# A change to a kernel

A Trainium2 kernel in raw Bass. Each change is traced through the code before it is run; then its result is given, and at the end why.

## The inputs

From the reference program:

~~~python
kernel_name = 'mk_early_fusion_d1_tok_img1024_r4_b38cc3'
~~~

The reference program's inputs, by name, type and shape:

~~~text
x: float32 [64, 3, 64, 64]
txt: float32 [64, 128, 256]
L0_tok_W: float32 [256, 768]
L0_tok_b: float32 [256]
L0_tok_pos_emb: float32 [16, 256]
L0_attn_log_dt: float32 [256, 1]
L0_attn_inv_w_real: float32 [256, 16]
L0_attn_w_imaginary: float32 [256, 16]
L0_attn_B: float32 [256, 16, 2]
L0_attn_P: float32 [1, 256, 16, 2]
L0_attn_C: float32 [256, 16, 2]
L0_attn_D: float32 [256]
L0_ffn_attention_mask: float32 [4, 1, 1024, 1024]
L0_ffn_position_ids: int32 [4, 1024]
L0_ffn_router_w: float32 [256, 1]
L0_ffn_router_b: float32 [1]
L0_ffn_wq: float32 [256, 256]
L0_ffn_wk: float32 [256, 256]
L0_ffn_wv: float32 [256, 256]
L0_ffn_wo: float32 [256, 256]
L0_ffn_w1: float32 [256, 1024]
L0_ffn_w2: float32 [1024, 256]
L0_ffn_ln1: float32 [256]
L0_ffn_ln2: float32 [256]
~~~

## The kernel

This version passes the check below. Parts that the changes do not touch are left out, as marked.

~~~python
from contextlib import ExitStack
import numpy as np
import concourse.bass as bass
from concourse import mybir
F32 = mybir.dt.float32
F16 = mybir.dt.float16
BF16 = mybir.dt.bfloat16
I32 = mybir.dt.int32
U32 = mybir.dt.uint32
ALU = mybir.AluOpType
ACT = mybir.ActivationFunctionType
AX = mybir.AxisListType.X
P = 128
S = 64
TOK = 144
D = 256
POS = TOK // 2
CH = 8
NCH = POS // CH
KC = 768 // P
FR = S // 2 + 1
HG = 8
HF = D // HG
TCH = 16
NT = D // TCH
TRING = 3
UCH = 64
NU = D // UCH
QT = 4
NB = S // QT
GRP = 8
NGRP = D // GRP
CSLOT = 2
SIL = 3
KSEL = int(0.125 * TOK) - 1
SLOT = 32
HD = 16
FF = 1024
FC = FF // P
SG = 4
SQ = S // SG
NC = SQ * KSEL
NQ = S // 4
NBB = 4
LN_EPS = 1e-5
RMS_EPS = 1e-6
T_PEAK = 1024.0
X_GAIN = 64.0
NEG = -3.0e38
SKIP_ROW = 30000.0
PI_LOW = 3.1415925
TWO_PI = (6.28125, 0.0019350051879882812, float(2 * np.pi - 6.28125 - 0.0019350051879882812))
ORDER = [1, 2, 3, 0, 4, 5, 6, 7, 8]
def gemm_plan():
    plan = [("cs", s, i) for s in range(SG) for i in range(2)] + [("u", s, i) for s in range(SG) for i in range(2)]
    plan += [("mask", 0, 0)]
    def project(s):
        return ([("xt", s, i) for i in range(4)] + [(w, s, h) for h in range(2) for w in ("q", "qr", "k", "kr")]
                + [("v", s, i) for i in range(4)])
    def mlp(s):
        return ([("x2t", s, i) for i in range(4)] + [("h", s, i) for i in range(FC)] + [("y", s, i) for i in range(2)]
                + [("yt", s, i) for i in range(4)])
# ... lines 63 to 70 left out
BY_ACT = ("cs", "xt", "v", "x2t", "h")
def build(nc, a, out):
    with ExitStack() as ctx:
        def sb(name, shape, dt=F32):
            return ctx.enter_context(nc.sbuf_tensor(name, shape, dt))
        def sem(name):
            return ctx.enter_context(nc.semaphore(name))
        ctx.enter_context(nc.allow_non_contiguous_dma(reason="short rows of the kernel and of constants"))
        h1_rows = nc.dram_tensor("h1_rows", [S * TOK, D], F32, kind="Internal").ap()
        h0 = sb("h0", [P, POS, D])
        work = sb("work", [P, 24576])
        wbuf = sb("wbuf", [P, 20 * D])
        wsm = wbuf[:, 0:12 * D].rearrange("p (w c d) -> p w c d", w=6, c=2)
        w2 = wbuf[:, 12 * D:20 * D].rearrange("p (f d) -> p f d", f=FC)
# ... lines 85 to 87 left out
        vec = sb("vec", [P, 8, POS])
# ... lines 89 to 94 left out
        rwb = sb("rwb", [P, D])
        w1f = w1[:, :, :].rearrange("p a b -> p (a b)")
        V_S, V_D, V_Q, V_W, V_R, V_B, V_A, V_Z = range(8)
        wf = work[:, :]
        hn = wf[:, 0:18432].bitcast(F16).rearrange("p (c l j d) -> p c l j d", c=NCH, l=2, j=CH)
        hn32 = wf[:, 0:18432].rearrange("p (c j d) -> p c j d", c=NCH, j=CH)
        toep = wf[:, 18432:24576].bitcast(F16).rearrange("p (r t l c) -> p r t l c", r=TRING, t=P, l=2)
        stage = wbuf[:, 0:16 * D].bitcast(F16).rearrange("p (b x c) -> p b x c", b=UCH // TCH, c=TCH)
        img = wf[:, 18432:24576].rearrange("p (k n q) -> p k n q", k=KC, n=CH)
        wT = wsm[:, 0:3].rearrange("p a b d -> p (a b d)").rearrange("p (k d) -> p k d", k=KC)
        brow = wsm[:, 3, 0]
        posb = w2
        t32_even = w1f.rearrange("p (j d) -> p j d", j=CH)
        def sil(n):
            return w1f[:, (n % SIL) * GRP * POS:(n % SIL + 1) * GRP * POS]
        late = h0[:, 5 * CH:POS].rearrange("p j d -> p (j d)")
        rhsA = late[:, 0:2048].rearrange("p (f c e) -> p f c e", f=HF, c=8)
        rhsB = late[:, 2048:4096].rearrange("p (f c e) -> p f c e", f=HF, c=8)
        NE = HF * FR
# ... lines 114 to 122 left out
        gs = wf[:, 4096:8192].rearrange("p (q d) -> p q d", q=NQ)
        xT = wf[:, 8192:9216].rearrange("p (c n) -> p c n", c=2)
        hnr = wf[:, 9216:9728].rearrange("p (b d) -> p b d", b=2)
        hnr2 = wf[:, 9728:10240].rearrange("p (b d) -> p b d", b=2)
        tab = wf[:, 8192:10240].rearrange("p (k b f n) -> p k b f n", k=2, b=NBB, f=2)
# ... lines 128 to 130 left out
        cs = wf[:, 12896:15072].rearrange("p (f n) -> p f n", f=2)
# ... lines 132 to 136 left out
        x1 = wf[:, 22496:24544].rearrange("p (b q d) -> p b q d", b=2, q=4)
        am = wf[:, 22496:23648].rearrange("p (k b n) -> p k b n", k=2, b=NBB)
        tk = wf[0:S, 4096:8192].rearrange("p (x n) -> p x n", n=256)
        rp = wf[:, 4096:8192].rearrange("p (x n) -> p x n", n=256)
        dg = wf[0:S, 19424:19968].bitcast(BF16).rearrange("p (t i) -> p t i", t=S)
        ones_b = wf[0:S, 19968:20032].bitcast(BF16)
        hT = h0[:, 0:9].rearrange("p j d -> p (j d)")[:, 0:FC * NC].rearrange("p (f n) -> p f n", f=FC)
# ... lines 144 to 147 left out
        def col(name, n=1):
            if name not in cols:
                cols[name] = sum(w for _, w in cols.values()), n
            o, w = cols[name]
            assert o + w <= 32
            return small[:, o:o + w]
# ... lines 154 to 169 left out
        ssq2 = s4v[:, 7, 16:32]
# ... lines 171 to 173 left out
        posi = small[:, 192:200].bitcast(I32)
        invf = small[:, 200:216]
        base = s4in[0:S].rearrange("p a b -> p (a b)")[:, 0:TOK]
        c_c, c_s, c_e = s4c[:, 0:FR], s4c[:, FR:2 * FR], s4c[:, 2 * FR:]
        psum = ctx.enter_context(nc.psum_tensor("psum", [P, 8, 512], F32))
        names = """const s4in rope img pos khl act_s4 dve x rhs q g k am amt amb emb embv var std nrm t32 hi lo
            tz conv built tba tbv sil addv addp wload w1load wready mload var3 std3 rows w72 wmov idx idxp idxr ind seldg oh
            tabf tabs tab tokload rvar rstd g1 ssq rms1 rms1r gemm evv eva qk sc pin pexp pt pv ot x1 ssq2 rms2 rms2r
            hrow h2row fin outc outd mbank h1out poolw""".split()
        s = {n: sem("s_" + n) for n in names}
# ... lines 184 to 187 left out
        use_of = {u: n for n, u in enumerate(plan)}
        emptied = []
# ... lines 190 to 197 left out
        def later_builds(n):
            m = 2 * NB + 2 * (n - 4)
            return (m, m + 1) if 2 * NB <= m < NU * NB else ()
        def unit_kept(eng, u):
            for by in ("tba", "tbv"):
                count = max([c for b, c in toep_emptied[:(u + 1) * NB] if b == by] + [0])
                if count:
                    eng.wait_ge(s[by], count)
        def placed(eng, n):
            eng.wait_ge(s_toep[n % TRING], 32 * (n // TRING + 1))
        def keep_toep(eng, copy, m):
            u, k = divmod(m, NB)
            if u >= 2 and k < 2:
                for n in range(4 * (u - 2) + 1, 4 * (u - 2) + 4):
                    placed(eng, n)
            eng.wait_ge(s["built"], m + 1)
            h = slice(64 * (u % 2), 64 * (u % 2) + 64)
            copy(stage[h, :, k * 2 * QT:(k + 1) * 2 * QT, :].rearrange("p b x c -> p x b c"),
                 psum[h, 4 + m % 4, :].rearrange("p (x b c) -> p x b c", b=UCH // TCH, c=TCH)).then_inc(s[toep_emptied[m][0]], 1)
        def bank(u):
            return psum[:, 4 + use_of[u] % 4, :]
        def pos_of(c):
            return slice(c * CH, c * CH + CH)
        def t32(n):
            return t32_even if n % 2 == 0 else hn32[:, ORDER[-1]]
        def row1(x, n):
            return x.rearrange("p (o d) -> p o d", o=1).to_broadcast([x.shape[0], n, x.shape[1]])
        def col1(x, n):
            return x.rearrange("p (f o) -> p f o", o=1).to_broadcast([x.shape[0], x.shape[1], n])
        def add_group(eng, n):
            x = h0[:, :, n * GRP:(n + 1) * GRP]
            return eng.tensor_tensor(x, x, sil(n).rearrange("p (c j) -> p j c", c=GRP), ALU.add)
        block = ctx.enter_context(nc.Block())
        @block.sync
        def _(sp):
# ... lines 233 to 241 left out
            def text(c):
                for g in range(2):
                    lo = (c - 1) * CH + 64 * g
                    sp.dma_start(h0[64 * g:64 * g + 64, pos_of(c), :], a["txt"][:, lo:lo + CH, :]).then_inc(s_txt[c], 16)
# ... lines 246 to 248 left out
            for g in range(2):
                sp.dma_start(posb[64 * g:64 * g + 64, :, :],
                             a["pos_emb"][g * 8:g * 8 + 8, :].rearrange("(o n) d -> o n d", o=1).to_broadcast([64, 8, D])
                             ).then_inc(s["pos"], 16)
            sp.dma_start(brow, a["b"].rearrange("(o d) -> o d", o=1).to_broadcast([P, D])).then_inc(s["pos"], 16)
            for c in range(2, 5):
                text(c)
            sp.wait_ge(s["khl"], 1)
            for c in range(5, 9):
                text(c)
            sp.wait_ge(s["tz"], 2)
            for n in range(NT):
                u, k = divmod(n, UCH // TCH)
                if k == 0:
                    unit_kept(sp, u)
                if n >= TRING:
                    sp.wait_ge(s["conv"], TCH // GRP * (n - TRING + 1))
                for g in range(2):
                    h = slice(64 * (u % 2), 64 * (u % 2) + 64)
# ... lines 268 to 270 left out
                placed(sp, n)
            for i, w in ((0, "wq"), (1, "wk"), (4, "wv"), (5, "wo")):
                sp.dma_start(wsm[:, i], a[w].rearrange("(c p) d -> p c d", p=P)).then_inc(s["wload"], 16)
            sp.dma_start(w2, a["w2"].rearrange("(c p) d -> p c d", p=P)).then_inc(s["wload"], 16)
            sp.wait_ge(s["built"], NU * NB)
            sp.dma_start(base, a["base"]).then_inc(s["tokload"], 16)
            sp.wait_ge(s["addv"], NGRP // 2)
            sp.wait_ge(s["addp"], NGRP // 2)
            rows = h1_rows.rearrange("(s t) d -> s t d", t=TOK)
            for g in range(2):
                sp.dma_start(rows[:, 8 * g:8 * g + 8, :], h0[64 * g:64 * g + 64, 0:8, :]).then_inc(s["h1out"], 16)
                sp.dma_start(rows[:, 16 + 64 * g:80 + 64 * g, :], h0[64 * g:64 * g + 64, 8:POS, :]).then_inc(s["h1out"], 16)
            sp.dma_start(w1[:, :, :], a["w1"].rearrange("(c p) f -> p c f", p=P)).then_inc(s["w1load"], 16)
            sp.dma_start(am[:, 0], a["mask"][:, 0:P, :].rearrange("b j n -> j b n")).then_inc(s["mload"], 16)
            sp.dma_start(am[0:TOK - P, 1], a["mask"][:, P:TOK, :].rearrange("b j n -> j b n")).then_inc(s["mload"], 16)
            for c in range(NCH):
                sp.wait_ge(s["outc"], c + 1)
                for g in range(2):
                    lo = 8 * g if c == 0 else 16 + 64 * g + (c - 1) * CH
                    sp.dma_start(out[:, lo:lo + CH, :], h0[64 * g:64 * g + 64, pos_of(c), :]).then_inc(s["outd"], 16)
            sp.wait_ge(s["outd"], 32 * NCH)
        @block.tensor
        def _(pe):
# ... lines 294 to 301 left out
            def embed(j):
                if j >= 2:
                    pe.wait_ge(s["embv"], j - 1)
                for k in range(KC):
                    ins = mm(psum[:, j % 2, 0:D], img[:, k, j, :], wT[:, k, :], start=(k == 0), stop=(k == KC - 1))
                ins.then_inc(s["emb"], 1)
# ... lines 308 to 322 left out
            def build(m):
                if m >= 4:
                    by, count = toep_emptied[m - 4]
                    pe.wait_ge(s[by], count)
                u, k = divmod(m, NB)
                for i in range(QT):
                    t = k * QT + i
                    ins = mm(psum[64 * (u % 2):64 * (u % 2) + 64, 4 + m % 4, i * 2 * UCH:(i + 1) * 2 * UCH],
                             pick[:, S - 1 - t:2 * S - 1 - t], kp[:, :, u * UCH:(u + 1) * UCH], start=True, stop=True)
                ins.then_inc(s["built"], 1)
# ... lines 333 to 370 left out
            def begin(u):
                n = use_of[u]
                if n >= 4:
                    by, count = emptied[n - 4]
                    pe.wait_ge(s["eva"] if by else s["evv"], count)
                return bank(u)
# ... lines 377 to 441 left out
            def attend(g):
                pe.wait_ge(s["pt"], g + 1)
                pe.wait_ge(s["eva"], emptied[use_of[("v", g, 3)]][1])
                for q in range(4):
                    for h in range(2):
                        for b in range(4):
                            for r in range(4):
                                ins = mm(psum[32 * r:32 * r + 32, b, (2 * q + h) * 34:(2 * q + h) * 34 + 34],
                                         vv[32 * b:32 * b + KSEL, g % 2, q, h * P + 32 * r:h * P + 32 * r + 32],
                                         prT[32 * b:32 * b + KSEL, q, r, 2 * h:2 * h + 2, 0:KSEL], start=True, stop=True)
                ins.then_inc(s["pv"], 1)
            def merge(g):
                pe.wait_ge(s["ot"], g + 1)
                for i in range(4):
                    o = begin(("o", g, i))
                    for h in range(2):
                        ins = mm(o[:, 0:D], oT[:, i, h].rearrange("p b i -> p (b i)"), wsm[:, 5, h, :],
                                 start=(h == 0), stop=(h == 1))
                    ins.then_inc(s["gemm"], 1)
            def mlp(g):
                for i in range(4):
                    o = begin(("x2t", g, i))
                    pe.wait_ge(s["h2row"], 4 * g + i + 1)
                    for c in range(2):
                        ins = pe.transpose(o[:, c * P:(c + 1) * P], hnr2[:, i % 2, c * P:(c + 1) * P], ident[:, :])
                    ins.then_inc(s["gemm"], 1)
                pe.wait_ge(s["eva"], emptied[use_of[("x2t", g, 3)]][1])
                if g == 0:
                    pe.wait_ge(s["wready"], 2)
                for f in range(FC):
                    o = begin(("h", g, f))
                    for c in range(2):
                        x = x2T[:, c, :].rearrange("p (t i) -> p t i", i=SLOT)[:, :, 0:KSEL]
                        ins = mm(o[:, 0:NC], w1[:, c, f * P:(f + 1) * P], x, start=(c == 0), stop=(c == 1))
                    ins.then_inc(s["gemm"], 1)
                for h in range(2):
                    o = begin(("y", g, h))
                    for f in range(FC):
                        if h == 0:
                            pe.wait_ge(s["eva"], emptied[use_of[("h", g, f)]][1])
                        ins = mm(o[:, 0:NC], w2[:, f, h * P:(h + 1) * P], hT[:, f, :], start=(f == 0), stop=(f == FC - 1))
                    ins.then_inc(s["gemm"], 1)
                pe.wait_ge(s["evv"], emptied[use_of[("y", g, 1)]][1])
                for i in range(4):
                    o = begin(("yt", g, i))
                    for h in range(2):
                        ins = pe.transpose(o[:, h * P:(h + 1) * P], yT[:, h, 4 * i:4 * i + 4, :].rearrange("p t i -> p (t i)"),
                                           ident[:, :])
                    ins.then_inc(s["gemm"], 1)
# ... lines 491 to 501 left out
        def _(act):
            fn = act.activation
            act.wait_ge(s["s4in"], 32)
            fn(s4v[:, 0, :], s4in[:, 0, :], ACT.Exp).then_inc(s["act_s4"], 1)
            fn(s4v[:, 1, :], s4in[:, 1, :], ACT.Exp).then_inc(s["act_s4"], 1)
            for n, c in enumerate(ORDER):
                act.wait_ge(s["var"], n + 1)
                fn(vec[:, V_D, pos_of(c)], vec[:, V_Q, pos_of(c)], ACT.Sqrt, bias=eps_ln, scale=1.0 / D).then_inc(s["std"], 1)
                act.wait_ge(s["nrm"], n + 1)
                if n == NCH - 1:
                    act.wait_ge(s["lo"], n)
# ... lines 513 to 515 left out
                ins.then_inc(s["hi"], 1)
                for m in range(6 * (n - 3), min(6 * (n - 2), 2 * NB)) if n >= 3 else ():
                    keep_toep(act, act.copy, m)
            act.wait_ge(s["lo"], NCH)
            for n in range(NGRP):
                act.wait_ge(s["conv"], n + 1)
                if n >= SIL:
                    act.wait_ge(s["addv"] if (n - SIL) % 2 == 0 else s["addp"], (n - SIL) // 2 + 1)
                k = 2 * (n % CSLOT)
                fn(sil(n).rearrange("p (b x) -> p b x", b=2), psum[:, k:k + 2, 0:4 * POS], ACT.Silu, scale=yscale
                   ).then_inc(s["sil"], 1)
                for m in later_builds(n)[0:1]:
                    keep_toep(act, act.copy, m)
            act.wait_ge(s["var3"], 1)
            fn(vec[:, V_D, :], vec[:, V_Q, :], ACT.Sqrt, bias=eps_ln, scale=1.0 / D).then_inc(s["std3"], 1)
            act.wait_ge(s["tabf"], 1)
            fn(rp[:, 4:5, 0:P], rp[:, 2:3, 0:P], ACT.Sin).then_inc(s["tabs"], 1)
            fn(rp[:, 5:6, 0:P], rp[:, 3:4, 0:P], ACT.Sin).then_inc(s["tabs"], 1)
            for g in range(SG):
                q4 = slice(4 * g, 4 * g + 4)
                act.wait_ge(s["rvar"], g + 1)
                fn(sd[:, q4], sq_[:, q4], ACT.Sqrt, bias=eps_ln, scale=1.0 / D).then_inc(s["rstd"], 1)
                act.wait_ge(s["rows"], g + 1)
                for q in range(4 * g, 4 * g + 4):
                    fn(gs[:, q], h1s[:, q], ACT.Identity, bias=nb[:, q:q + 1], scale=rr[:, q:q + 1]).then_inc(s["g1"], 1)
                    act.wait_ge(s["g1"], q + 1)
                    if q >= 2:
                        act.wait_ge(s["ssq"], q - 1)
                    fn(tmp[:, q % 2, 0:D], gs[:, q], ACT.Square, accum_out=ssq[:, q:q + 1]).then_inc(s["ssq"], 1)
                act.wait_ge(s["ssq"], 4 * g + 4)
                fn(rms1[:, q4], ssq[:, q4], ACT.Sqrt, bias=eps_rms, scale=1.0 / D).then_inc(s["rms1"], 1)
            def empty(u, dst, src, func=ACT.Copy):
                act.wait_ge(s["gemm"], use_of[u] + 1)
                fn(dst, src, func).then_inc(s["eva"], 1)
            for g in range(SG):
                for i in range(2):
                    empty(("cs", g, i), cs[:, i, g * NC:(g + 1) * NC], bank(("cs", g, i))[:, 0:NC])
            def project(g):
                act.wait_ge(s["rms1r"], g + 1)
                for i in range(4):
                    q = 4 * g + i
                    if q < 2:
                        act.wait_ge(s["ssq"], NQ)
                        act.wait_ge(s["eva"], emptied[use_of[("cs", SG - 1, 1)]][1])
                    else:
                        act.wait_ge(s["gemm"], use_of[("xt", (q - 2) // 4, (q - 2) % 4)] + 1)
                    fn(hnr[:, i % 2], gs[:, q], ACT.Identity, scale=r1[:, q:q + 1]).then_inc(s["hrow"], 1)
                    if i >= 1:
                        turn(g, i - 1)
# ... lines 565 to 569 left out
            def turn(g, i):
                if g >= 1:
                    act.wait_ge(s["gemm"], use_of[("v", g - 1, 3)] + 1)
                empty(("xt", g, i), xT[:, :, i * P:(i + 1) * P], bank(("xt", g, i))[:, 0:2 * P].rearrange("p (c n) -> p c n", c=2))
            def mlp(g):
                for i in range(4):
                    act.wait_ge(s["evv"], emptied[use_of[("o", g, i)]][1])
                    if g or i >= 2:
                        act.wait_ge(s["gemm"], use_of[("x2t", *divmod(4 * g + i - 2, 4))] + 1)
                    else:
                        act.wait_ge(s["eva"], emptied[use_of[("cs", SG - 1, 1)]][1])
                    fn(hnr2[:, i % 2], x1[:, g % 2, i], ACT.Square, accum_out=ssq2[:, 4 * g + i:4 * g + i + 1]).then_inc(s["ssq2"], 1)
                    act.wait_ge(s["ssq2"], 4 * g + i + 1)
                    fn(rms2[:, 4 * g + i:4 * g + i + 1], ssq2[:, 4 * g + i:4 * g + i + 1], ACT.Sqrt, bias=eps_rms,
                       scale=1.0 / D).then_inc(s["rms2"], 1)
                    act.wait_ge(s["rms2r"], 4 * g + i + 1)
                    fn(hnr2[:, i % 2], x1[:, g % 2, i], ACT.Identity, scale=rr2[:, 4 * g + i:4 * g + i + 1]).then_inc(s["h2row"], 1)
                    if g >= 1:
                        act.wait_ge(s["gemm"], use_of[("h", g - 1, FC - 1)] + 1)
                    else:
                        act.wait_ge(s["outd"], 32 * NCH)
                    empty(("x2t", g, i), x2T[:, :, i * P:(i + 1) * P],
                          bank(("x2t", g, i))[:, 0:2 * P].rearrange("p (c n) -> p c n", c=2))
                for f in range(FC):
                    if g >= 1:
                        act.wait_ge(s["gemm"], use_of[("y", g - 1, 1)] + 1)
                    empty(("h", g, f), hT[:, f, :], bank(("h", g, f))[:, 0:NC], ACT.Gelu_apprx_tanh)
            def exps(g):
                act.wait_ge(s["pin"], g + 1)
                p3 = pr.rearrange("p q r c i -> p (q r c) i")[:, :, 0:KSEL]
                fn(p3, p3, ACT.Exp).then_inc(s["pexp"], 1)
            project(0)
            for g in range(SG):
# ... lines 603 to 609 left out
        def _(v):
            done = [0]
            TT = v.tensor_tensor
            def link(ins):
                done[0] += 1
                ins.then_inc(s["dve"], 1)
                v.wait_ge(s["dve"], done[0])
            def moments(dst_s, dst_d, dst_q, x):
                TT(dst_s, x[:, :, 1], x[:, :, 4], ALU.add)
                TT(dst_q, x[:, :, 2], x[:, :, 5], ALU.add)
                link(TT(dst_d, x[:, :, 1], x[:, :, 4], ALU.subtract))
                link(v.scalar_tensor_tensor(dst_d, dst_d, D / 4.0, dst_d, ALU.mult, ALU.mult))
                return TT(dst_q, dst_q, dst_d, ALU.add)
# ... lines 623 to 661 left out
            def kernel_spectrum():
                v.wait_ge(s["q"], 1)
                link(v.tensor_copy(late[0:FR, 0:2048], psum[0:FR, 4:8, :].rearrange("p b x -> p (b x)")))
                v.wait_ge(s["const"], 128)
                q = [qs[:, i] for i in range(8)]
                g = [gt[:, i] for i in range(8)]
                c = dft[:, 2 * S:2 * S + 1]
                TT(g[0], q[1], q[2], ALU.mult)
                TT(g[1], q[5], q[6], ALU.mult)
                TT(g[2], q[1], q[6], ALU.mult)
                link(TT(g[3], q[5], q[2], ALU.mult))
                TT(g[0], g[0], g[1], ALU.subtract)
                link(TT(g[2], g[2], g[3], ALU.add))
                v.tensor_scalar(g[0], g[0], c, None, ALU.mult)
                v.tensor_scalar(g[2], g[2], c, None, ALU.mult)
                v.tensor_scalar(g[4], q[3], c, 1.0, ALU.mult, ALU.add)
                link(v.tensor_scalar(g[5], q[7], c, None, ALU.mult))
                TT(g[6], g[4], g[4], ALU.mult)
                link(TT(g[7], g[5], g[5], ALU.mult))
                link(TT(g[6], g[6], g[7], ALU.add))
                link(v.reciprocal(g[6], g[6]))
                TT(g[1], g[0], g[4], ALU.mult)
                TT(g[3], g[2], g[5], ALU.mult)
                TT(g[7], g[2], g[4], ALU.mult)
                link(TT(g[0], g[0], g[5], ALU.mult))
                TT(g[1], g[1], g[3], ALU.add)
                link(TT(g[7], g[7], g[0], ALU.subtract))
                TT(g[1], g[1], g[6], ALU.mult)
                link(TT(g[7], g[7], g[6], ALU.mult))
                TT(g[0], q[0], g[1], ALU.subtract)
                link(TT(g[2], q[4], g[7], ALU.subtract))
                v.sem_inc(s["g"], 1)
            def kernel_parts():
                v.wait_ge(s["k"], 1)
                link(v.tensor_copy(ksb, psum[0:S, 2, 0:D]))
                link(v.tensor_scalar(kneg, ksb, -1.0, None, ALU.mult))
                link(TT(kneg, kneg, ksb, ALU.max))
                v.reduce_max(am64[0:S], kneg, AX).then_inc(s["am"], 1)
                v.wait_ge(s["amt"], 1)
                link(v.reduce_max(am1[0:1], psum[0:1, 3, 0:S], AX))
                v.tensor_scalar(am1[0:1], am1[0:1], 1e-30, None, ALU.max).then_inc(s["am"], 1)
                v.wait_ge(s["amt"], 2)
                link(v.tensor_copy(amax, psum[:, 3, 128:129]))
                v.tensor_scalar(yscale, amax, 1.0 / (T_PEAK * X_GAIN), None, ALU.mult).then_inc(s["amb"], 1)
                link(v.reciprocal(kscale, amax))
                link(v.tensor_scalar(kscale, kscale, T_PEAK, None, ALU.mult))
                link(v.tensor_scalar(ksb, ksb, kscale[0:S], None, ALU.mult))
                link(v.tensor_copy(kp[:, 0], ksb))
                link(TT(kp[:, 1], ksb, kp[:, 0], ALU.subtract))
                v.sem_inc(s["khl"], 1)
            def low_part(n):
                v.wait_ge(s["hi"], n + 1)
                v.wait_ge(s["t32"], n + 1)
                TT(hn[:, ORDER[n], 1], t32(n), hn[:, ORDER[n], 0], ALU.subtract).then_inc(s["lo"], 1)
            for n, c in enumerate(ORDER):
                if c == 0:
                    for j in range(CH):
                        v.wait_ge(s["emb"], j + 1)
                        TT(h0[:, j, :], psum[:, j % 2, 0:D], posb[:, j, :], ALU.add).then_inc(s["embv"], 1)
                    v.wait_ge(s["embv"], CH)
                else:
                    v.wait_ge(s_txt[c], 32)
# ... lines 724 to 726 left out
                p = pos_of(c)
                moments(vec[:, V_S, p], vec[:, V_D, p], vec[:, V_Q, p], st[:, p, :]).then_inc(s["var"], 1)
                if n >= 1:
                    low_part(n - 1)
                v.wait_ge(s["std"], n + 1)
                link(v.reciprocal(vec[:, V_R, p], vec[:, V_D, p]))
                link(v.tensor_scalar(vec[:, V_R, p], vec[:, V_R, p], X_GAIN, None, ALU.mult))
                v.scalar_tensor_tensor(vec[:, V_B, p], vec[:, V_S, p], -0.5, vec[:, V_R, p], ALU.mult, ALU.mult
                                       ).then_inc(s["nrm"], 1)
                if n == 0:
                    kernel_spectrum()
                if n == 1:
                    kernel_parts()
            low_part(NCH - 1)
            for n in range(0, NGRP, 2):
                v.wait_ge(s["sil"], n + 1)
                add_group(v, n).then_inc(s["addv"], 1)
                for m in later_builds(n)[1:] + later_builds(n + 1)[1:]:
                    keep_toep(v, v.tensor_copy, m)
            v.wait_ge(s["addv"], NGRP // 2)
            v.wait_ge(s["addp"], NGRP // 2)
            for q in range(POS):
                ins = v.bn_stats(st[:, q, :], h0[:, q, :])
            link(ins)
            moments(vec[:, V_S, :], vec[:, V_D, :], vec[:, V_Q, :], st[:, :, :]).then_inc(s["var3"], 1)
            v.wait_ge(s["conv"], NGRP)
            for q in range(POS):
                v.tensor_tensor_reduce(hn32[:, q // CH, q % CH, :], h0[:, q, :], rwb[:, :], 1.0, 0.0, ALU.mult, ALU.add,
                                       vec[:, V_W, q:q + 1])
            link(v.reduce_sum(srw, rwb[:, :], AX))
            v.wait_ge(s["std3"], 1)
            link(v.reciprocal(vec[:, V_R, :], vec[:, V_D, :]))
            link(v.scalar_tensor_tensor(vec[:, V_B, :], vec[:, V_S, :], -0.5, vec[:, V_R, :], ALU.mult, ALU.mult))
            TT(vec[:, V_W, :], vec[:, V_W, :], vec[:, V_R, :], ALU.mult)
            link(v.tensor_scalar(vec[:, V_A, :], vec[:, V_R, :], 1.0, None, ALU.add))
            link(v.scalar_tensor_tensor(vec[:, V_W, :], vec[:, V_B, :], srw, vec[:, V_W, :], ALU.mult, ALU.add))
            link(v.tensor_scalar(vec[:, V_W, :], vec[:, V_W, :], rbias, None, ALU.add))
            v.sem_inc(s["w72"], 1)
            v.wait_ge(s["rope"], 32)
            PX = P
            for k in range(2):
                v.tensor_copy(rp[:, 0, k * 64:k * 64 + 64].rearrange("p (b d) -> p b d", b=NBB),
                              col1(posi[:, k * NBB:(k + 1) * NBB], HD))
            ins = v.memset(ones_b, 1.0)
            link(ins)
            link(TT(rp[:, 0, 0:PX].rearrange("p (x d) -> p x d", d=HD), rp[:, 0, 0:PX].rearrange("p (x d) -> p x d", d=HD),
                    row1(invf, 8), ALU.mult))
            link(v.tensor_scalar(rp[:, 1, 0:PX], rp[:, 0, 0:PX], float(1 / (2 * np.pi)), 12582912.0, ALU.mult, ALU.add))
            link(v.tensor_scalar(rp[:, 1, 0:PX], rp[:, 1, 0:PX], -12582912.0, None, ALU.add))
            for part in TWO_PI:
                link(v.scalar_tensor_tensor(rp[:, 0, 0:PX], rp[:, 1, 0:PX], -part, rp[:, 0, 0:PX], ALU.mult, ALU.add))
            link(v.tensor_scalar(rp[:, 2, 0:PX], rp[:, 0, 0:PX], float(np.pi / 2), None, ALU.add))
            link(v.tensor_scalar(rp[:, 6, 0:PX], rp[:, 2, 0:PX], float(np.pi), float(-2 * np.pi), ALU.is_gt, ALU.mult))
            link(TT(rp[:, 2, 0:PX], rp[:, 2, 0:PX], rp[:, 6, 0:PX], ALU.add))
            v.tensor_scalar(rp[:, 2, 0:PX], rp[:, 2, 0:PX], PI_LOW, -PI_LOW, ALU.min, ALU.max)
            link(v.tensor_scalar(rp[:, 3, 0:PX], rp[:, 0, 0:PX], PI_LOW, -PI_LOW, ALU.min, ALU.max))
            v.sem_inc(s["tabf"], 1)
            v.wait_ge(s["tabs"], 2)
            for k in range(2):
                for f in range(2):
                    for b in range(NBB):
                        ins = v.tensor_copy(tab[:, k, b, f, :].rearrange("p (h d) -> p h d", d=HD),
                                            row1(rp[:, 4 + f, (k * NBB + b) * HD:(k * NBB + b + 1) * HD], 8))
            link(ins)
            v.sem_inc(s["tab"], 1)
            W, W2, W3, gtm, eqm, pre, sel, key, _, m8 = (tk[:, i, 0:TOK] for i in range(10))
            v.wait_ge(s["wmov"], 1)
            for g in range(2):
                v.tensor_copy(W[:, 8 * g:8 * g + 8], psum[0:S, 0, g * POS:g * POS + 8])
                ins = v.tensor_copy(W[:, 16 + 64 * g:80 + 64 * g], psum[0:S, 0, g * POS + 8:(g + 1) * POS])
            link(ins)
            def top24(x, y, z):
                link(v.max(m8[:, 0:8], x))
                link(v.match_replace(y, m8[:, 0:8], x, NEG))
                link(v.max(m8[:, 8:16], y))
                link(v.match_replace(z, m8[:, 8:16], y, NEG))
                link(v.max(m8[:, 16:24], z))
# ... lines 804 to 832 left out
            v.sem_inc(s["idx"], 1)
            link(TT(dg, tok[:, 0:KSEL].rearrange("p (o i) -> p o i", o=1).to_broadcast([S, S, KSEL]),
                    col1(ident[0:S, 0:S], KSEL), ALU.mult))
            v.sem_inc(s["seldg"], 1)
# ... lines 837 to 840 left out
            v.sem_inc(s["idxr"], 1)
# ... lines 842 to 845 left out
            v.sem_inc(s["oh"], 1)
            def begin(u):
                v.wait_ge(s["gemm"], use_of[u] + 1)
                return bank(u)
# ... lines 850 to 860 left out
                v.scalar_tensor_tensor(nb[:, q4], sm[:, q4], -0.5, rr[:, q4], ALU.mult, ALU.mult).then_inc(s["rows"], 1)
# ... lines 862 to 869 left out
            def junk(q):
                return vv.rearrange("p b q d -> p (b q) d")[:, q % 8]
# ... lines 872 to 877 left out
                    v.tensor_copy(su[0:rows, 2 + i, g * NC:(g + 1) * NC], o[0:rows, 0:NC]).then_inc(s["evv"], 1)
# ... lines 879 to 881 left out
            v.tensor_copy(msk, o[:, 0:NC].rearrange("p (q k) -> p q k", q=NQ)).then_inc(s["evv"], 1)
# ... lines 883 to 905 left out
            def softmax(g):
                v.wait_ge(s["sc"], g + 1)
                if g >= 1:
                    v.wait_ge(s["pv"], g)
                p4 = pr.rearrange("p q r c i -> p (q r c) i")[:, :, 0:KSEL]
                for r in range(4):
                    ins = TT(pr[:, :, r, :, 0:KSEL], psum[:, r, 0:4 * 4 * KSEL].rearrange("p (q c k) -> p q c k", q=4, c=4),
                             msk[:, 4 * g:4 * g + 4, :].rearrange("p q (o k) -> p q o k", o=1).to_broadcast([P, 4, 4, KSEL]),
                             ALU.add)
                link(ins)
                link(v.reduce_max(mx, p4, AX))
                TT(p4, p4, col1(mx, KSEL), ALU.subtract).then_inc(s["pin"], 1)
            def weights(g):
                p4 = pr.rearrange("p q r c i -> p (q r c) i")[:, :, 0:KSEL]
                v.wait_ge(s["pexp"], g + 1)
                link(v.reduce_sum(rinv, p4, AX))
                link(v.reciprocal(rinv, rinv))
                link(TT(p4, p4, col1(rinv, KSEL), ALU.mult))
                v.transpose(prT.rearrange("p q r c i -> p (q r c i)"), pr.rearrange("p q r c i -> p (q r c i)")
                            ).then_inc(s["pt"], 1)
            def heads_out(g):
                v.wait_ge(s["pv"], g + 1)
                if g >= 1:
                    v.wait_ge(s["gemm"], use_of[("o", g - 1, 3)] + 1)
                o8 = oT.rearrange("p q h b i -> p (q h) b i")
                pp = psum[:, 0:4, 0:8 * 34].rearrange("p b (x e i) -> p b x e i", x=8, e=2)
# ... lines 932 to 938 left out
            def merge(g):
                for i in range(4):
                    o = begin(("o", g, i))
                    if g >= 2:
                        v.wait_ge(s_scat[g - 2], 64)
                    TT(x1[:, g % 2, i], o[:, 0:D], gs[:, 4 * g + i], ALU.add).then_inc(s["evv"], 1)
            def rms2_of(g):
                for i in range(4):
                    q = 4 * g + i
                    v.wait_ge(s["rms2"], q + 1)
                    v.reciprocal(rr2[:, q:q + 1], rms2[:, q:q + 1]).then_inc(s["rms2r"], 1)
            def mlp(g):
                rms2_of(g)
                if g == 0:
                    v.wait_ge(s["outd"], 32 * NCH)
                    link(v.memset(yT.rearrange("p h t i -> p (h t i)"), 0.0))
                for h in range(2):
                    o = begin(("y", g, h))
                    if g >= 1:
                        v.wait_ge(s["gemm"], use_of[("yt", g - 1, 3)] + 1)
                    v.tensor_copy(yT[:, h, :, 0:KSEL], o[:, 0:NC].rearrange("p (t i) -> p t i", t=SQ)).then_inc(s["evv"], 1)
                for i in range(4):
                    q = 4 * g + i
                    o = begin(("yt", g, i))
                    x = x1[:, g % 2, i]
                    TT(x, x, o[:, 0:D], ALU.add).then_inc(s["evv"], 1)
                    v.wait_ge(s["evv"], emptied[use_of[("yt", g, i)]][1])
                    v.scalar_tensor_tensor(x, x, wsel[:, q:q + 1], h1s[:, q], ALU.mult, ALU.add).then_inc(s["fin"], 1)
# ... lines 967 to 978 left out
        def _(pool):
            pool.wait_ge(s["x"], 1)
            for n, c in enumerate(ORDER):
                pool.wait_ge(s["nrm"], n + 1)
                if n >= 2:
                    pool.wait_ge(s["lo"], n - 1)
                for j in range(CH):
                    q = c * CH + j
# ... lines 987 to 989 left out
                if ORDER[n] == 0:
                    for g in range(2):
                        z = toep[64 * g:64 * g + 64, :, 64 - 64 * g:128 - 64 * g].rearrange("p r t l c -> p r (t l c)")
                        if g == 0:
                            pool.wait_ge(s["t32"], n + 1)
                        else:
                            pool.wait_ge(s["tz"], 1)
                        pool.memset(z, 0.0).then_inc(s["tz"], 1)
                    pool.wait_ge(s["tz"], 2)
            for n in range(1, NGRP, 2):
                pool.wait_ge(s["sil"], n + 1)
                add_group(pool, n).then_inc(s["addp"], 1)
            pool.wait_ge(s["wload"], 80)
            k = [0]
            def link(ins):
                k[0] += 1
                ins.then_inc(s["poolw"], 1)
                pool.wait_ge(s["poolw"], k[0])
            for c in range(2):
                pool.tensor_scalar(wsm[:, 0, c], wsm[:, 0, c], lnw[:, c:c + 1], HD ** -0.5, ALU.mult, ALU.mult)
# ... lines 1010 to 1018 left out
            pool.sem_inc(s["wready"], 1)
            pool.wait_ge(s["h1out"], 64)
            pool.wait_ge(s["idxr"], 1)
            for q in range(NQ):
                pool.indirect_dma_start(h1s[:, q, :], None, h1_rows, bass.IndirectOffsetOnAxis(ap=idxg[:, q:q + 1], axis=0),
# ... lines 1024 to 1027 left out
                    ins = pool.tensor_scalar(h0[:, q, :], h0[:, q, :], vec[:, V_A, q:q + 1], vec[:, V_B, q:q + 1],
                                             ALU.mult, ALU.add)
                ins.then_inc(s["outc"], 1)
            pool.wait_ge(s["w1load"], 16)
            for c in range(2):
                ins = pool.tensor_scalar(w1[:, c], w1[:, c], lnw[:, 2 + c:3 + c], None, ALU.mult)
            link(ins)
            pool.sem_inc(s["wready"], 1)
            pool.wait_ge(s["outd"], 32 * NCH)
            for q in range(NQ):
                pool.wait_ge(s["fin"], q + 1)
                pool.indirect_dma_start(out.rearrange("s t d -> (s t) d"), bass.IndirectOffsetOnAxis(ap=idxs[:, q:q + 1], axis=0),
                                        x1[:, q // 4 % 2, q % 4, :], None, bounds_check=S * TOK - 1, oob_is_err=False
                                        ).then_inc(s_scat[q // 4], 16)
            for g in range(SG):
                pool.wait_ge(s_scat[g], 64)
def _constants():
    m = np.arange(FR)
# ... lines 1046 to 1072 left out
    def states(x):
        return x.reshape(HF, HG, 16).transpose(2, 1, 0).reshape(P, HF)
# ... lines 1075 to 1093 left out
def program(nc, arrays):
    args = {n: nc.dram_tensor("in_" + n, x.shape, mybir.dt.from_np(x.dtype), kind="ExternalInput").ap()
            for n, x in arrays.items()}
    out = nc.dram_tensor("out_rows", (S, TOK, D), F32, kind="ExternalOutput").ap()
    build(nc, args, out)
def kernel(**inputs):
    import concourse.bacc as bacc
    from concourse.bass_utils import run_bass_kernel_spmd as run
    arrays = {**_lay_out(inputs), **_constants()}
    nc = bacc.Bacc("TRN2", target_bir_lowering=False, num_devices=1)
    program(nc, arrays)
    r = run(nc, [{"in_" + n: x for n, x in arrays.items()}], core_ids=[0])
    return r.results[0]["out_rows"]
~~~

## The check

Each version is built for the chip and then run in the instruction-level simulator with its race detector on. The run must end, and the outputs must be finite and agree with the reference within bounds. A version can fail by a data race, a semaphore race, a deadlock, NaN or inf, wrong values, a read of memory that it has not written, or a refusal by the build. The simulator fills memory that was never written with NaN and refuses most reads of bytes that still belong to an earlier tile. The race detector takes semaphore waits and drains, with what follows from them, as order. Queue order serves between TensorE's matmuls and transposes, except in the row-tile case below; on another engine it does not order a compute instruction's write after an earlier compute instruction's read, whatever the distance. It also counts as data races, when nothing orders them, two engines on one PSUM bank and 32-partition quadrant, reads included; two matmuls from different row tiles of one tiling mode into one bank and quadrant; and two Pool instructions in which different Q7 cores both read or both write the same 16 partitions, the cores being counted from each operand's start partition. A wait on an engine's compute instruction covers its earlier compute instructions. Most reads of SBUF or PSUM bytes last written under another tensor's name are refused, padding included.

## Change 1, to the kernel above

~~~diff
--- before.py
+++ after.py
@@ -48,6 +48,7 @@
 X_GAIN = 64.0
 NEG = -3.0e38
 SKIP_ROW = 30000.0
+RW_ACT = 4
 PI_LOW = 3.1415925
 TWO_PI = (6.28125, 0.0019350051879882812, float(2 * np.pi - 6.28125 - 0.0019350051879882812))
 ORDER = [1, 2, 3, 0, 4, 5, 6, 7, 8]
@@ -101,6 +102,7 @@
         toep = wf[:, 18432:24576].bitcast(F16).rearrange("p (r t l c) -> p r t l c", r=TRING, t=P, l=2)
         stage = wbuf[:, 0:16 * D].bitcast(F16).rearrange("p (b x c) -> p b x c", b=UCH // TCH, c=TCH)
         img = wf[:, 18432:24576].rearrange("p (k n q) -> p k n q", k=KC, n=CH)
+        junk4 = wf[:, 20448:22496].rearrange("p (j d) -> p j d", j=CH)
         wT = wsm[:, 0:3].rearrange("p a b d -> p (a b d)").rearrange("p (k d) -> p k d", k=KC)
         brow = wsm[:, 3, 0]
         posb = w2
@@ -137,7 +139,7 @@
         x1 = wf[:, 22496:24544].rearrange("p (b q d) -> p b q d", b=2, q=4)
         am = wf[:, 22496:23648].rearrange("p (k b n) -> p k b n", k=2, b=NBB)
         tk = wf[0:S, 4096:8192].rearrange("p (x n) -> p x n", n=256)
-        rp = wf[:, 4096:8192].rearrange("p (x n) -> p x n", n=256)
+        rp = wbuf[:, 16 * D:18 * D].rearrange("p (x n) -> p x n", n=P)
         dg = wf[0:S, 19424:19968].bitcast(BF16).rearrange("p (t i) -> p t i", t=S)
         ones_b = wf[0:S, 19968:20032].bitcast(BF16)
         hT = h0[:, 0:9].rearrange("p j d -> p (j d)")[:, 0:FC * NC].rearrange("p (f n) -> p f n", f=FC)
@@ -177,7 +179,7 @@
         c_c, c_s, c_e = s4c[:, 0:FR], s4c[:, FR:2 * FR], s4c[:, 2 * FR:]
         psum = ctx.enter_context(nc.psum_tensor("psum", [P, 8, 512], F32))
         names = """const s4in rope img pos khl act_s4 dve x rhs q g k am amt amb emb embv var std nrm t32 hi lo
-            tz conv built tba tbv sil addv addp wload w1load wready mload var3 std3 rows w72 wmov idx idxp idxr ind seldg oh
+            tz rwprod rwdot conv built tba tbv sil addv addp wload w1load wready mload var3 std3 rows w72 wmov idx idxp idxr ind seldg oh
             tabf tabs tab tokload rvar rstd g1 ssq rms1 rms1r gemm evv eva qk sc pin pexp pt pv ot x1 ssq2 rms2 rms2r
             hrow h2row fin outc outd mbank h1out poolw""".split()
         s = {n: sem("s_" + n) for n in names}
@@ -271,7 +273,6 @@
                 placed(sp, n)
             for i, w in ((0, "wq"), (1, "wk"), (4, "wv"), (5, "wo")):
                 sp.dma_start(wsm[:, i], a[w].rearrange("(c p) d -> p c d", p=P)).then_inc(s["wload"], 16)
-            sp.dma_start(w2, a["w2"].rearrange("(c p) d -> p c d", p=P)).then_inc(s["wload"], 16)
             sp.wait_ge(s["built"], NU * NB)
             sp.dma_start(base, a["base"]).then_inc(s["tokload"], 16)
             sp.wait_ge(s["addv"], NGRP // 2)
@@ -280,6 +281,8 @@
             for g in range(2):
                 sp.dma_start(rows[:, 8 * g:8 * g + 8, :], h0[64 * g:64 * g + 64, 0:8, :]).then_inc(s["h1out"], 16)
                 sp.dma_start(rows[:, 16 + 64 * g:80 + 64 * g, :], h0[64 * g:64 * g + 64, 8:POS, :]).then_inc(s["h1out"], 16)
+            sp.wait_ge(s["tab"], 1)
+            sp.dma_start(w2, a["w2"].rearrange("(c p) d -> p c d", p=P)).then_inc(s["w1load"], 16)
             sp.dma_start(w1[:, :, :], a["w1"].rearrange("(c p) f -> p c f", p=P)).then_inc(s["w1load"], 16)
             sp.dma_start(am[:, 0], a["mask"][:, 0:P, :].rearrange("b j n -> j b n")).then_inc(s["mload"], 16)
             sp.dma_start(am[0:TOK - P, 1], a["mask"][:, P:TOK, :].rearrange("b j n -> j b n")).then_inc(s["mload"], 16)
@@ -516,6 +519,8 @@
                 ins.then_inc(s["hi"], 1)
                 for m in range(6 * (n - 3), min(6 * (n - 2), 2 * NB)) if n >= 3 else ():
                     keep_toep(act, act.copy, m)
+            act.wait_ge(s["tabf"], 1)
+            fn(rp[:, 2:4], rp[:, 2:4], ACT.Sin).then_inc(s["tabs"], 1)
             act.wait_ge(s["lo"], NCH)
             for n in range(NGRP):
                 act.wait_ge(s["conv"], n + 1)
@@ -526,11 +531,13 @@
                    ).then_inc(s["sil"], 1)
                 for m in later_builds(n)[0:1]:
                     keep_toep(act, act.copy, m)
+            for c in range(RW_ACT):
+                act.wait_ge(s["rwprod"], c + 1)
+                for q in range(c * CH, (c + 1) * CH):
+                    ins = fn(hn32[:, c, q % CH, :], hn32[:, c, q % CH, :], ACT.Identity, accum_out=vec[:, V_W, q:q + 1])
+            ins.then_inc(s["rwdot"], 1)
             act.wait_ge(s["var3"], 1)
             fn(vec[:, V_D, :], vec[:, V_Q, :], ACT.Sqrt, bias=eps_ln, scale=1.0 / D).then_inc(s["std3"], 1)
-            act.wait_ge(s["tabf"], 1)
-            fn(rp[:, 4:5, 0:P], rp[:, 2:3, 0:P], ACT.Sin).then_inc(s["tabs"], 1)
-            fn(rp[:, 5:6, 0:P], rp[:, 3:4, 0:P], ACT.Sin).then_inc(s["tabs"], 1)
             for g in range(SG):
                 q4 = slice(4 * g, 4 * g + 4)
                 act.wait_ge(s["rvar"], g + 1)
@@ -573,12 +580,6 @@
                 empty(("xt", g, i), xT[:, :, i * P:(i + 1) * P], bank(("xt", g, i))[:, 0:2 * P].rearrange("p (c n) -> p c n", c=2))
             def mlp(g):
                 for i in range(4):
-                    act.wait_ge(s["evv"], emptied[use_of[("o", g, i)]][1])
-                    if g or i >= 2:
-                        act.wait_ge(s["gemm"], use_of[("x2t", *divmod(4 * g + i - 2, 4))] + 1)
-                    else:
-                        act.wait_ge(s["eva"], emptied[use_of[("cs", SG - 1, 1)]][1])
-                    fn(hnr2[:, i % 2], x1[:, g % 2, i], ACT.Square, accum_out=ssq2[:, 4 * g + i:4 * g + i + 1]).then_inc(s["ssq2"], 1)
                     act.wait_ge(s["ssq2"], 4 * g + i + 1)
                     fn(rms2[:, 4 * g + i:4 * g + i + 1], ssq2[:, 4 * g + i:4 * g + i + 1], ACT.Sqrt, bias=eps_rms,
                        scale=1.0 / D).then_inc(s["rms2"], 1)
@@ -709,6 +710,32 @@
                 link(v.tensor_copy(kp[:, 0], ksb))
                 link(TT(kp[:, 1], ksb, kp[:, 0], ALU.subtract))
                 v.sem_inc(s["khl"], 1)
+            def rope_angles():
+                v.wait_ge(s["rope"], 32)
+                v.wait_ge(s["embv"], CH)
+                for k in range(2):
+                    ins = v.tensor_copy(rp[:, 0, k * 64:k * 64 + 64].rearrange("p (b d) -> p b d", b=NBB),
+                                        col1(posi[:, k * NBB:(k + 1) * NBB], HD))
+                link(ins)
+                x = rp[:, 0].rearrange("p (x d) -> p x d", d=HD)
+                link(TT(x, x, row1(invf, 8), ALU.mult))
+                link(v.tensor_scalar(rp[:, 1], rp[:, 0], float(1 / (2 * np.pi)), 12582912.0, ALU.mult, ALU.add))
+                link(v.tensor_scalar(rp[:, 1], rp[:, 1], -12582912.0, None, ALU.add))
+                for part in TWO_PI:
+                    link(v.scalar_tensor_tensor(rp[:, 0], rp[:, 1], -part, rp[:, 0], ALU.mult, ALU.add))
+                link(v.tensor_scalar(rp[:, 2], rp[:, 0], float(np.pi / 2), None, ALU.add))
+                link(v.tensor_scalar(rp[:, 1], rp[:, 2], float(np.pi), float(-2 * np.pi), ALU.is_gt, ALU.mult))
+                link(TT(rp[:, 2], rp[:, 2], rp[:, 1], ALU.add))
+                v.tensor_scalar(rp[:, 2], rp[:, 2], PI_LOW, -PI_LOW, ALU.min, ALU.max)
+                link(v.tensor_scalar(rp[:, 3], rp[:, 0], PI_LOW, -PI_LOW, ALU.min, ALU.max))
+                v.sem_inc(s["tabf"], 1)
+            def normaliser(n):
+                p = pos_of(ORDER[n])
+                v.wait_ge(s["std"], n + 1)
+                link(v.reciprocal(vec[:, V_R, p], vec[:, V_D, p]))
+                link(v.tensor_scalar(vec[:, V_R, p], vec[:, V_R, p], X_GAIN, None, ALU.mult))
+                v.scalar_tensor_tensor(vec[:, V_B, p], vec[:, V_S, p], -0.5, vec[:, V_R, p], ALU.mult, ALU.mult
+                                       ).then_inc(s["nrm"], 1)
             def low_part(n):
                 v.wait_ge(s["hi"], n + 1)
                 v.wait_ge(s["t32"], n + 1)
@@ -727,16 +754,17 @@
                 p = pos_of(c)
                 moments(vec[:, V_S, p], vec[:, V_D, p], vec[:, V_Q, p], st[:, p, :]).then_inc(s["var"], 1)
                 if n >= 1:
-                    low_part(n - 1)
-                v.wait_ge(s["std"], n + 1)
-                link(v.reciprocal(vec[:, V_R, p], vec[:, V_D, p]))
-                link(v.tensor_scalar(vec[:, V_R, p], vec[:, V_R, p], X_GAIN, None, ALU.mult))
-                v.scalar_tensor_tensor(vec[:, V_B, p], vec[:, V_S, p], -0.5, vec[:, V_R, p], ALU.mult, ALU.mult
-                                       ).then_inc(s["nrm"], 1)
+                    normaliser(n - 1)
+                if n >= 2:
+                    low_part(n - 2)
                 if n == 0:
                     kernel_spectrum()
                 if n == 1:
                     kernel_parts()
+                if n == 4:
+                    rope_angles()
+            normaliser(NCH - 1)
+            low_part(NCH - 2)
             low_part(NCH - 1)
             for n in range(0, NGRP, 2):
                 v.wait_ge(s["sil"], n + 1)
@@ -750,10 +778,14 @@
             link(ins)
             moments(vec[:, V_S, :], vec[:, V_D, :], vec[:, V_Q, :], st[:, :, :]).then_inc(s["var3"], 1)
             v.wait_ge(s["conv"], NGRP)
-            for q in range(POS):
-                v.tensor_tensor_reduce(hn32[:, q // CH, q % CH, :], h0[:, q, :], rwb[:, :], 1.0, 0.0, ALU.mult, ALU.add,
+            v.memset(ones_b, 1.0)
+            def junk_of(q):
+                return (hn32[:, q // CH] if q // CH != RW_ACT else junk4)[:, q % CH, :]
+            for q in range(RW_ACT * CH, POS):
+                v.tensor_tensor_reduce(junk_of(q), h0[:, q, :], rwb[:, :], 1.0, 0.0, ALU.mult, ALU.add,
                                        vec[:, V_W, q:q + 1])
             link(v.reduce_sum(srw, rwb[:, :], AX))
+            v.wait_ge(s["rwdot"], 1)
             v.wait_ge(s["std3"], 1)
             link(v.reciprocal(vec[:, V_R, :], vec[:, V_D, :]))
             link(v.scalar_tensor_tensor(vec[:, V_B, :], vec[:, V_S, :], -0.5, vec[:, V_R, :], ALU.mult, ALU.mult))
@@ -762,33 +794,6 @@
             link(v.scalar_tensor_tensor(vec[:, V_W, :], vec[:, V_B, :], srw, vec[:, V_W, :], ALU.mult, ALU.add))
             link(v.tensor_scalar(vec[:, V_W, :], vec[:, V_W, :], rbias, None, ALU.add))
             v.sem_inc(s["w72"], 1)
-            v.wait_ge(s["rope"], 32)
-            PX = P
-            for k in range(2):
-                v.tensor_copy(rp[:, 0, k * 64:k * 64 + 64].rearrange("p (b d) -> p b d", b=NBB),
-                              col1(posi[:, k * NBB:(k + 1) * NBB], HD))
-            ins = v.memset(ones_b, 1.0)
-            link(ins)
-            link(TT(rp[:, 0, 0:PX].rearrange("p (x d) -> p x d", d=HD), rp[:, 0, 0:PX].rearrange("p (x d) -> p x d", d=HD),
-                    row1(invf, 8), ALU.mult))
-            link(v.tensor_scalar(rp[:, 1, 0:PX], rp[:, 0, 0:PX], float(1 / (2 * np.pi)), 12582912.0, ALU.mult, ALU.add))
-            link(v.tensor_scalar(rp[:, 1, 0:PX], rp[:, 1, 0:PX], -12582912.0, None, ALU.add))
-            for part in TWO_PI:
-                link(v.scalar_tensor_tensor(rp[:, 0, 0:PX], rp[:, 1, 0:PX], -part, rp[:, 0, 0:PX], ALU.mult, ALU.add))
-            link(v.tensor_scalar(rp[:, 2, 0:PX], rp[:, 0, 0:PX], float(np.pi / 2), None, ALU.add))
-            link(v.tensor_scalar(rp[:, 6, 0:PX], rp[:, 2, 0:PX], float(np.pi), float(-2 * np.pi), ALU.is_gt, ALU.mult))
-            link(TT(rp[:, 2, 0:PX], rp[:, 2, 0:PX], rp[:, 6, 0:PX], ALU.add))
-            v.tensor_scalar(rp[:, 2, 0:PX], rp[:, 2, 0:PX], PI_LOW, -PI_LOW, ALU.min, ALU.max)
-            link(v.tensor_scalar(rp[:, 3, 0:PX], rp[:, 0, 0:PX], PI_LOW, -PI_LOW, ALU.min, ALU.max))
-            v.sem_inc(s["tabf"], 1)
-            v.wait_ge(s["tabs"], 2)
-            for k in range(2):
-                for f in range(2):
-                    for b in range(NBB):
-                        ins = v.tensor_copy(tab[:, k, b, f, :].rearrange("p (h d) -> p h d", d=HD),
-                                            row1(rp[:, 4 + f, (k * NBB + b) * HD:(k * NBB + b + 1) * HD], 8))
-            link(ins)
-            v.sem_inc(s["tab"], 1)
             W, W2, W3, gtm, eqm, pre, sel, key, _, m8 = (tk[:, i, 0:TOK] for i in range(10))
             v.wait_ge(s["wmov"], 1)
             for g in range(2):
@@ -941,7 +946,15 @@
                     o = begin(("o", g, i))
                     if g >= 2:
                         v.wait_ge(s_scat[g - 2], 64)
-                    TT(x1[:, g % 2, i], o[:, 0:D], gs[:, 4 * g + i], ALU.add).then_inc(s["evv"], 1)
+                    q = 4 * g + i
+                    TT(x1[:, g % 2, i], o[:, 0:D], gs[:, q], ALU.add).then_inc(s["evv"], 1)
+                    v.wait_ge(s["evv"], emptied[use_of[("o", g, i)]][1])
+                    if q >= 2:
+                        v.wait_ge(s["gemm"], use_of[("x2t", *divmod(q - 2, 4))] + 1)
+                    else:
+                        v.wait_ge(s["eva"], emptied[use_of[("cs", SG - 1, 1)]][1])
+                    v.tensor_tensor_reduce(hnr2[:, i % 2], x1[:, g % 2, i], x1[:, g % 2, i], 1.0, 0.0, ALU.mult, ALU.add,
+                                           ssq2[:, q:q + 1]).then_inc(s["ssq2"], 1)
             def rms2_of(g):
                 for i in range(4):
                     q = 4 * g + i
@@ -999,7 +1012,19 @@
             for n in range(1, NGRP, 2):
                 pool.wait_ge(s["sil"], n + 1)
                 add_group(pool, n).then_inc(s["addp"], 1)
-            pool.wait_ge(s["wload"], 80)
+            pool.wait_ge(s["addv"], NGRP // 2)
+            pool.wait_ge(s["addp"], NGRP // 2)
+            pool.wait_ge(s["conv"], NGRP)
+            for c in range(RW_ACT):
+                pool.tensor_tensor(hn32[:, c], h0[:, pos_of(c), :], row1(rwb[:, :], CH), ALU.mult).then_inc(s["rwprod"], 1)
+            pool.wait_ge(s["tabs"], 1)
+            for k in range(2):
+                for f in range(2):
+                    ins = pool.tensor_copy(tab[:, k, :, f, :].rearrange("p b (h d) -> p b h d", d=HD),
+                                           rp[:, 2 + f, k * 64:k * 64 + 64].rearrange("p (b o d) -> p b o d", b=NBB, o=1)
+                                           .to_broadcast([P, NBB, 8, HD]))
+            ins.then_inc(s["tab"], 1)
+            pool.wait_ge(s["wload"], 64)
             k = [0]
             def link(ins):
                 k[0] += 1
@@ -1028,7 +1053,7 @@
                     ins = pool.tensor_scalar(h0[:, q, :], h0[:, q, :], vec[:, V_A, q:q + 1], vec[:, V_B, q:q + 1],
                                              ALU.mult, ALU.add)
                 ins.then_inc(s["outc"], 1)
-            pool.wait_ge(s["w1load"], 16)
+            pool.wait_ge(s["w1load"], 32)
             for c in range(2):
                 ins = pool.tensor_scalar(w1[:, c], w1[:, c], lnw[:, 2 + c:3 + c], None, ALU.mult)
             link(ins)
~~~

### Trace

**Step 1. The diff, in order.**
- `RW_ACT = 4`.
- `junk4`: work columns 20448:22496, shaped [P, 8, 256].
- `rp`: from work 4096:8192 to wbuf 4096:4608, four rows of 128.
- New semaphores `rwprod`, `rwdot`.
- SP: the w2 load moves behind a `tab` wait and increments `w1load`.
- ACT: one Sin over `rp[:, 2:4]` ahead of the SiLU loop; 32 Identity ops with `accum_out` into `V_W`; the Square block in `mlp` goes.
- DVE: `rope_angles` at n == 4; `normaliser` runs one chunk late, `low_part` two late; dot products only for q = 32..71; the old angle and `tab` code goes.
- DVE `merge`: adds the sum of squares into `ssq2`, with `evv`, `gemm` or `eva` waits.
- Pool: products into `hn32[:, 0:4]`, four `tab` copies, `wload` 64, `w1load` 32.

**Step 2. `rp` and w2.** Does the new `rp` hit anything live? `stage` ends at 16*D = 4096, so it is disjoint. `posb` is w2, columns 3072:5120, and covers it. DVE reads `posb` at ORDER position 3 with `embv` increments, and `rope_angles` runs at position 4 after `v.wait_ge(s["embv"], CH)`. That closes the overwrite. The four rows end at 4608, and only rows 0 to 3 are used. `rp[:, 1]` is reused for the comparison result only after its last reader is linked. ACT waits `tabf` 1, and Pool waits `tabs` 1. The w2 DMA waits `tab` 1, after every read of `rp`; `placed(sp, n)` for all n has already finished the stage reads.

**Step 3. DMA counts.** `wload` now gets 4 × 16 = 64, matching Pool's 64. `w1load` gets 32 from w2 and w1, and Pool waits for the full 32, so no partial sum can pass it. PE reads w2 after `wready` 2, which follows. Can SP's `tab` wait form a cycle? Pool reaches `tab` after `addv`, `addp`, `conv` and `tabs`. Its `h1out` wait comes later, and SP issues those DMAs before its own `tab` wait. No cycle there.

**Step 4. The delayed normaliser.** At n = 0 DVE posts `var` 1. ACT posts `std` 1 and waits `nrm` 1. At n = 1 DVE posts `var` 2, then `normaliser(0)` gives `nrm` 1, so ACT produces `hi` 1. At n = 2 `normaliser(1)` needs `std` 2, which follows `hi` 1, and `low_part(0)` gives `lo` 1, which Pool's position 2 needs. At n = 5, `normaliser(4)` then `low_part(3)` keep the same spacing. `khl` is posted at n = 1, ahead of the text loads for chunks 5 to 8. At the end `normaliser(8)` posts `nrm` 9, `low_part(7)` posts `lo` 8, which ACT's last position waits for, and `low_part(8)` follows `hi` 9. This drains.

**Step 5. The 72 dot products.** Pool writes `hn32[:, 0:4]`, work 0:8192, after `conv` 32 and both add counts. ACT takes chunk c after `rwprod` c + 1 and writes `V_W` columns 0..31; DVE writes 32..71. Do DVE's junk outputs meet `tab` at 8192:10240? That is exactly hn32 chunk 4, and `junk_of` sends chunk 4 to `junk4`. `junk4` starts after `ones_b` (ends 20032) and ends where `am` starts, 22496. Toeplitz reads there are finished by `v.wait_ge(s["conv"], NGRP)`. DVE waits `rwdot` 1 before combining `V_W` and before `tk` overwrites 4096:8192; the last ACT increment covers its earlier instructions. Pool's operands are all in SBUF, so it touches no PSUM. The `tab` consumer is in omitted lines; the increment sits on Pool's last copy, and waiting on it covers the other three.

**Step 6. `merge` against `mlp`.** Take g = 0 by hand.
- q = 0: `TT(x1...)`, then a wait for its own `evv`, then `eva` for the last cs evacuation. The reduction writes `hnr2[:, 0]` and `ssq2` reaches 1.
- q = 1: the same, `ssq2` 2.
- q = 2: DVE posts `evv`, then executes `v.wait_ge(s["gemm"], use_of[("x2t", *divmod(q - 2, 4))] + 1)`, which is x2t (0, 0).

Who can satisfy that wait? PE increments `gemm` in plan order, and for x2t (0, 0) it first waits `pe.wait_ge(s["h2row"], 4 * g + i + 1)`, that is `h2row` 1. ACT's `mlp(0)`, i = 0, passes `ssq2` 1, posts `rms2` 1, then waits `act.wait_ge(s["rms2r"], 4 * g + i + 1)`, that is `rms2r` 1, before the Identity that posts `h2row`. The printed increment of `rms2r` is in `rms2_of`, on DVE, called as the first line of DVE's `mlp(g)`.

**Step 7. Can DVE reach `rms2_of(0)` before that wait resolves?** The calls of DVE's main loop are among omitted lines, but the printed bodies constrain them. `merge(0)` is one Python loop issuing q = 0..3 consecutively with no reciprocal inside. `rms2_of(0)` cannot usefully be issued ahead of the whole of `merge(0)`: its first wait is `rms2` 1, needing `ssq2` 1, which only `merge(0)` now makes. So either call order stalls one DVE stream. With `merge` first, the cycle is DVE at q = 2 → PE x2t (0, 0) → ACT `h2row` 1 → DVE `rms2r` 1, sitting behind DVE's own wait.

Was the former arrangement free of this? The removed Square waited for the same x2t on ACT, between `h2row` q - 1 and q, while DVE had finished all four adds and gone on to `rms2_of`. The wait moved from a loop interleaved with the reciprocals to one that precedes them all. Buffer depth confirms it: `hnr2` has two slots, and `merge` demands four before any normalisation.

**Step 8. Remaining points.** The buffer protection itself is sound: PE's x2t read follows ACT's rewrite of the slot, so the `gemm` wait would order DVE's reuse. The `evv` wait orders the x1 read after its write. `x1` for g ≥ 2 keeps its `s_scat` wait. None of this changes the cycle.

**Step 9. Weighing.** The early hunks trace clean in the printed lines, with no certain race before the attention stage. The stall at q = 2 of group 0 does not depend on timing: three engines wait on each other, and SP and Pool then wait for `fin` or finish. The forecast is a deadlock in `merge(0)`.

Verdict before the run: it deadlocks (chance of passing: 3 in 100).

### Result

The version deadlocked.

~~~text
DeadlockException: Deadlock detected!
simulate(): machine quiescent with 13 timeline(s) still parked — deadlock:
  Core 0: PE waits for ACT, ACT waits for DVE, DVE waits for PE.
  Core 0: PE is stuck at I-2187 (Matmult, kernel.py:415): s_hrow (Sem173) is 8 and must be >= 9. ACT I-3802 (Activation, kernel.py:569) would add 1, but comes 2 instructions after I-3799, where ACT is stuck; 7 more instructions would add to it.
  Core 0: ACT is stuck at I-3799 (Activation, kernel.py:601): s_pin (Sem164) is 1 and must be >= 2. DVE I-5086 (TensorTensor, kernel.py:922) would add 1, but comes 12 instructions after I-5071, where DVE is stuck; 2 more instructions would add to it.
  Core 0: DVE is stuck at I-5071 (CustomDveAnt, kernel.py:956): s_gemm (Sem159) is 53 and must be >= 70. PE I-2188 (Matmult, kernel.py:415) would add 1, but comes 1 instruction after I-2187, where PE
~~~

## Trying a fix

Steps 6 and 7 found the fault: DVE waits in `merge(0)` for `s_gemm` 70, x2t (0, 0), while it is 53. The message, cut short, closes the cycle earlier: PE lacks `s_hrow` 9, ACT `s_pin` 2 from DVE. The reduction belongs in `rms2_of`, beside its reciprocal.

~~~diff
--- before.py
+++ after.py
@@ -949,4 +949,7 @@
                     q = 4 * g + i
                     TT(x1[:, g % 2, i], o[:, 0:D], gs[:, q], ALU.add).then_inc(s["evv"], 1)
+            def rms2_of(g):
+                for i in range(4):
+                    q = 4 * g + i
                     v.wait_ge(s["evv"], emptied[use_of[("o", g, i)]][1])
                     if q >= 2:
@@ -956,7 +959,4 @@
                     v.tensor_tensor_reduce(hnr2[:, i % 2], x1[:, g % 2, i], x1[:, g % 2, i], 1.0, 0.0, ALU.mult, ALU.add,
                                            ssq2[:, q:q + 1]).then_inc(s["ssq2"], 1)
-            def rms2_of(g):
-                for i in range(4):
-                    q = 4 * g + i
                     v.wait_ge(s["rms2"], q + 1)
                     v.reciprocal(rr2[:, q:q + 1], rms2[:, q:q + 1]).then_inc(s["rms2r"], 1)
~~~

All four adds of `merge` finish without waiting for x2t, so DVE can go on to post `pin` 2. In `rms2_of` each x2t wait now follows the reciprocal of two rows earlier, as the removed ACT Square did. The `ssq2` chain still orders `hnr2` and later writes of `x1`. Counts stay the same. The risk is a fault in the MLP stage, with the moved w2 load or the omitted call order, which the deadlock hid. Chance of passing: 88 in 100.

The patched version passed the check.

The pass bears out the fault and shows that the hunks together keep the check clean, w2's moved load included; the patched version was not run on a chip. The patch cures the fault: the sum of squares stays on DVE, and the `gemm` wait keeps protecting `hnr2`. It gives up issuing each reduction right behind its add, since all four now follow `merge`. No hunk of change 1 was tested alone, so none is proven by itself.

## Why change 1 failed

The deciding rule comes from the code and the message: an engine that executes its stream in order must not wait for an increment that depends on its own later instructions. Before the change this wait stood in ACT's `mlp`, so DVE could finish `merge(0)` and go on. A chip would hang too: the Trainium skill's page "Debugging Trainium Hangs" names unsatisfiable semaphore waits as a cause.

The trace in hindsight. Steps 6 and 7 decided it: the blocking wait and q = 2 are right. The chain given in step 7, "PE x2t (0, 0) → ACT `h2row` 1 → DVE `rms2r` 1", is a real dependency cycle in the printed code, but not the one reported; the engines stopped before reaching it.

Step 6 is false in "for x2t (0, 0) it first waits": `o = begin(("x2t", g, i))` comes before the `h2row` wait. It also passed over the units that PE has to run between `o` of group 0 and x2t (0, 0), likely those of `project(2)`, as the assembly of the plan is left out.

Step 7 had the main loops' call order only by inference. The result settles that `merge(0)` precedes `softmax(1)` on DVE, and that the early hunks let the run get this far. The pass of the patched version adds that the reduction may sit in `rms2_of`, between the reciprocals.

To carry over. When a buffer-reuse wait moves from one engine to another, list what the new engine still has to issue after it, including the next group's pipelined stages, and check that the awaited count needs none of it.
